# A change to a kernel

A Trainium2 kernel in raw Bass. Each change is traced through the code before it is run; then its result is given, and at the end why.

## The kernel

This version passes the check below. Parts that the changes do not touch are left out, as marked.

~~~python
from contextlib import ExitStack
import concourse.bass as bass
from concourse import mybir
ALU = mybir.AluOpType
ACT = mybir.ActivationFunctionType
F32 = mybir.dt.float32
R32 = mybir.dt.float32r
I32 = mybir.dt.int32
BF16 = mybir.dt.bfloat16
P = 128
SEQS, SEQ, DIM = 2, 512, 512
KT = DIM // P
HEADS, HD = 128, 64
GROUPS, CHUNK = 8, 128
INTER = HEADS * HD
GCH = INTER // GROUPS
HALF = GCH // 2
HH = HALF // HD
NC = SEQ // CHUNK
TT = SEQS * SEQ // P
CONVS = GCH // P + 2
STEPS = 2 * NC
BODIES = SEQS * GROUPS
JOBS = CONVS + 2
NQ = 6
Q_DT, Q_DEC, Q_DR, Q_ECS, Q_CS, Q_CD = range(NQ)
EPS = 1e-5
DT_MIN, DT_MAX = 0.001, 100.0
HIDDEN = 1376
MT = HIDDEN // P
MREST = HIDDEN - MT * P
X_POS = [0, 2, 4, 5, 6, 7, 8, 9]
B_POS, C_POS = 1, 3
X_JOB = [0, 2, 4, 5, 7, 9, 10, 11]
B_JOB, C_JOB, G_JOB, BT_JOB = 1, 3, 6, 8
class Body:
    def __init__(self, n, seq, group):
        self.n, self.seq, self.group = n, seq, group
    def plus(self, d):
        if isinstance(self.n, int):
            return Body(self.n + d, (self.n + d) // GROUPS, (self.n + d) % GROUPS)
        return Body(self.n + d, self.seq, self.group + d)
    def exists(self):
        return not isinstance(self.n, int) or 0 <= self.n < BODIES
    def is_number(self, n):
        return isinstance(self.n, int) and self.n == n
def at(body, s, d):
    s += d
    return body.plus(s // STEPS), s % STEPS
def wait(eng, sem, count):
    if isinstance(count, int) and count <= 0:
        return
    eng.wait_ge(sem, count)
FILL, DRAIN = Body(-1, 0, 0), Body(BODIES, 0, 0)
# ... lines 55 to 67 left out
def build(nc, x, w_conv, w_gate, w_out, w_dt, conv_p, norm_p, head_p, consts, w1q, w1s, w3q, w3s,
# ... lines 69 to 71 left out
    cs_d = nc.dram_tensor("cs_d", (TT, HEADS, CHUNK), F32).ap()
    hp_d = nc.dram_tensor("hp_d", (SEQS, 2 * GROUPS, P, NQ, NC, HH), F32).ap()
    mamba_d = nc.dram_tensor("mamba_d", (TT, P, DIM), F32).ap()
    with ExitStack() as ctx:
        def sem(name):
            return ctx.enter_context(nc.semaphore(name))
        def alloc(stack, name, shape, dt=F32):
            return stack.enter_context(nc.sbuf_tensor(name, [P] + shape, dt))
# ... lines 80 to 83 left out
        main = ExitStack()
# ... lines 85 to 94 left out
        cw = alloc(main, "cw", [CONVS, 5])
        nw = alloc(main, "nw", [8])
        gate_hi = [alloc(main, f"gate_hi{h}", [KT, HALF], R32) for h in range(2)]
        gate_lo = [alloc(main, f"gate_lo{h}", [KT, HALF], R32) for h in range(2)]
        raw_o = alloc(main, "raw_o", [DIM])
        xt = alloc(main, "xt", [8, SEQ])
        gm = alloc(main, "gm", [NC, CHUNK])
        b_tok = alloc(main, "b_tok", [NC, P])
        gate2 = alloc(main, "gate2", [2, HALF])
        lm = alloc(main, "lm", [HH, CHUNK])
        cs_row = alloc(main, "cs_row", [HH, CHUNK])
        hp = [alloc(main, f"hp{h}", [NQ, NC, HH]) for h in range(2)]
        xdt = alloc(main, "xdt", [2, HALF])
        rstd_in = alloc(main, "rstd_in", [2, NC])
        rstd = alloc(main, "rstd", [NC])
        neg_half = alloc(main, "neg_half", [8])
        four_eps = alloc(main, "four_eps", [1])
        pre = ExitStack()
        x_in = alloc(pre, "x_in", [TT, DIM])
        stage = alloc(pre, "stage", [2 * GROUPS, NQ, NC, HH])
# ... lines 115 to 155 left out
        bank = [ctx.enter_context(nc.psum_tensor(f"bank{i}", [P, 512], F32)) for i in range(8)]
        ps_a, ps_g, ps_t, ps_yoff, ps_ydiag, ps_s, ps_o = bank[0:2], *bank[2:8]
# ... lines 158 to 172 left out
        qt_tr = sem("qt_tr")
        qt_ev = sem("qt_ev")
        cs_out = sem("cs_out")
        hp_out = sem("hp_out")
        init_p = sem("init_p")
        rawc_in = [sem(f"rawc_in{i}") for i in range(2)]
        rawg_in = sem("rawg_in")
        rawo_in = sem("rawo_in")
        hp_in = [sem(f"hp_in{i}") for i in range(2)]
        row_in = sem("row_in")
        whi_c, whi_g, whi_o = sem("whi_c"), sem("whi_g"), sem("whi_o")
        wn_o = sem("wn_o")
        wlo_c, wlo_g, wlo_o = sem("wlo_c"), sem("wlo_g"), sem("wlo_o")
        a_done = sem("a_done")
        a_free = sem("a_free")
        cw_half = sem("cw_half")
        cw_done, nw_done = sem("cw_done"), sem("nw_done")
        tap0 = sem("tap0")
        taps = sem("taps")
# ... lines 192 to 204 left out
        y_done = sem("y_done")
# ... lines 206 to 215 left out
        ylo_done = sem("ylo_done")
        o_done = sem("o_done")
        part0_done = sem("part0_done")
        part_done = sem("part_done")
        zero_done = sem("zero_done")
        acc_done = sem("acc_done")
        gate_done = sem("gate_done")
        tg_done = sem("tg_done")
        g2_done = sem("g2_done")
        seg_done = sem("seg_done")
        exp_done = sem("exp_done")
        sc_done = sem("sc_done")
        mamba_out = sem("mamba_out")
        q_in = [sem(f"q_in{i}") for i in range(3)]
        sh_in = sem("sh_in")
        nib_done = [sem(f"nib_done{i}") for i in range(3)]
        val_done = [sem(f"val_done{i}") for i in range(3)]
        fhi_done = [sem(f"fhi_done{i}") for i in range(3)]
        flo_done = [sem(f"flo_done{i}") for i in range(3)]
# ... lines 235 to 246 left out
        N_CHAIN_ACT = 3 * SEQS + 1 + TT
        def store_out(sp, t):
            sp.wait_ge(r2_done, t + 1)
            sp.dma_start(out_t[t], fh[:, t % 2, :]).then_inc(o_out[t % 2], 16)
        @block.sync
        def _(sp):
# ... lines 253 to 261 left out
            def load_conv(body, pos):
                wait(sp, wlo_c, CONVS * body.n + pos - 1)
                sp.dma_start(raw_c[:, pos % 2, :], w_conv[body.group, pos]).then_inc(rawc_in[pos % 2], 16)
            def load_gate(body, pos):
                wait(sp, wlo_g, 8 * body.n + pos)
                sp.dma_start(raw_g[:, :], w_gate[body.group, pos]).then_inc(rawg_in, 16)
            def load_out(body, pos):
                wait(sp, wlo_o, 8 * body.n + pos)
                sp.dma_start(raw_o[:, :], w_out[body.group, pos]).then_inc(rawo_in, 16)
            def load_hp(body, h):
                wait(sp, t_done, STEPS * (body.n - 1) + NC * h + NC)
                wait(sp, xd_done, STEPS * (body.n - 1) + NC * h + NC)
                sp.dma_start(hp[h][:, :, :, :], hp_d[body.seq, 2 * body.group + h]).then_inc(hp_in[h], 16)
            def load_row(body, s):
                wait(sp, seg_done, HH * (STEPS * body.n + s))
                sp.dma_start(cs_row[:, :, :],
                             cs_d[NC * body.seq + s % NC,
                                  bass.ds(2 * HH * body.group + HH * (s // NC), HH), :].partition_broadcast(P)
                             ).then_inc(row_in, 16)
            def step(body, s):
                for bd, pos in conv_pieces(*at(body, s, 1)) + late_pieces(*at(body, s, 1)):
                    if bd.exists() and not (bd.is_number(0) and pos < 2):
                        load_conv(bd, pos)
                bd, pos = gate_piece(*at(body, s, 1))
                if bd.exists() and not (bd.is_number(0) and pos == 0):
                    load_gate(bd, pos)
                bd, pos = out_piece(*at(body, s, 1))
                if bd.exists() and not (bd.is_number(0) and pos == 0):
                    load_out(bd, pos)
                if s == 0 and body.exists():
                    load_hp(body, 1)
                if s == 2 and body.is_number(0):
                    sp.wait_ge(hp_out, 16 * SEQS)
                if s == 5 and body.plus(1).exists() and not body.is_number(-1):
                    load_hp(body.plus(1), 0)
                bd, s2 = at(body, s, 2)
                if bd.exists() and not (bd.is_number(0) and s2 == 0):
                    load_row(bd, s2)
                if s == 2 and body.is_number(GROUPS):
                    sp.wait_ge(acc_done, 4 * GROUPS)
                    sp.dma_start(mamba_d[0:NC].rearrange("t p d -> p t d"), acc[:, :, :]).then_inc(mamba_out, 16)
# ... lines 303 to 315 left out
            def load_up(m, m_rows):
                for i, (wq, ws) in enumerate(((w1q, w1s), (w3q, w3s))):
                    wait(sp, flo_done[i], m)
                    v = [t[:, :].rearrange("p (k j) -> p k j", k=KT)[:, :, 0:m_rows] for t in (q_raw[i], q_s[i])]
                    sp.dma_start(v[0], wq[:, :, bass.ds(m * P, m_rows)]).then_inc(q_in[i], 16)
                    sp.dma_start(v[1], ws[:, :, bass.ds(m * P, m_rows)]).then_inc(q_in[i], 16)
            def load_down(m, m_rows):
                wait(sp, flo_done[2], m)
                sp.dma_start(q_raw[2][0:m_rows, :], w2q[bass.ds(m * P, m_rows), :]).then_inc(q_in[2], 16)
                sp.dma_start(q_s[2][0:m_rows, :], w2s[bass.ds(m * P, m_rows), :]).then_inc(q_in[2], 16)
            def ahead(s):
                if s == 2:
                    sp.wait_ge(a_done, JOBS * (BODIES - 1) + X_JOB[7] + 1)
                    load_up(0, P)
                    load_down(0, P)
                    sp.dma_start(shl[:, :], shifts[0]).then_inc(sh_in, 16)
                    sp.dma_start(shr[:, :], shifts[1]).then_inc(sh_in, 16)
                if s == 5:
                    load_up(1, P)
# ... lines 335 to 337 left out
            def load_q(m, k, rows):
                load_up(m, rows)
                load_down(m - 1, P)
# ... lines 341 to 356 left out
        def _(pe):
            def project(body, pos, job, w):
                pe.wait_ge(wlo_c, CONVS * body.n + pos + 1)
                wait(pe, a_free, JOBS * body.n + job - 1)
                t = slice(body.seq * SEQ, (body.seq + 1) * SEQ)
                split_mm(pe, ps_a[job % 2][:, :], [
                    (conv_hi[w][:, k, :], conv_lo[w][:, k, :], xn_hi[:, k, t], xn_lo[:, k, t])
                    for k in range(KT)]).then_inc(a_done, 1)
            def step(body, s):
# ... lines 366 to 371 left out
                if pv.exists():
                    pe.wait_ge(yg_done, n)
                    wait(pe, xdt_done, n + 1 if body.exists() else n)
                    for k in range(4):
                        mm = pe.transpose(ps_t[:, k * P:(k + 1) * P], yt[:, (s - 1) % 2, k * P:(k + 1) * P],
                                          ident[:, :])
                    mm.then_inc(ty_done, 1)
                c, h = s % NC, s // NC
                if body.exists():
                    if body.is_number(0) and s == 0:
                        pe.wait_ge(qt_ev, NQ * SEQS)
                    wait(pe, t_done, n)
                    pe.wait_ge(xdt_done, n + 1)
                    pe.wait_ge(sc_done, n + 1)
                    for j in range(HH):
                        mm = pe.matmul(ps_ydiag[:, j * HD:(j + 1) * HD], lm[:, j, :],
                                       xdt[:, s % 2, j * HD:(j + 1) * HD], start=True, stop=True)
                    if c > 0:
                        if s == 1:
                            pe.wait_ge(clo_done, body.n + 1)
                        pe.wait_ge(slo_done, 6 * body.n + 3 * h + c)
                        l = slice(c * CHUNK, (c + 1) * CHUNK)
                        mm = split_mm(pe, ps_yoff[:, :], [(c_hi[:, l], c_lo[:, l], state_hi[:, :], state_lo[:, :])])
                    mm.then_inc(y_done, 1)
                bd, k = at(body, s, 5)
                if bd.exists() and k < 2:
                    project(bd, (B_POS, C_POS)[k], (B_JOB, C_JOB)[k], 2)
                if nx.exists() and s == 7:
                    wait(pe, a_free, JOBS * nx.n + BT_JOB - 1)
                    for cc in range(NC):
                        t = slice(cc * CHUNK, (cc + 1) * CHUNK)
                        mm = pe.transpose(ps_a[BT_JOB % 2][:, t], b_t[:, t], ident[:, :])
                    mm.then_inc(a_done, 1)
                bd, s1 = at(body, s, 1)
                if bd.exists():
# ... lines 407 to 409 left out
                    if bd.is_number(0) and s1 == 0:
                        pe.wait_ge(qt_ev, NQ * (SEQS - 1) + 1)
                    wait(pe, g2_done, n)
                    t = slice(bd.seq * SEQ + (s1 % NC) * P, bd.seq * SEQ + (s1 % NC + 1) * P)
# ... lines 414 to 433 left out
                if bd.exists():
                    if s1 % NC == 0:
                        pe.wait_ge(conv_done, CONVS * bd.n + X_POS[4 * (s1 // NC) + 3] + 1)
                    if bd.is_number(0) and s1 == 0:
                        pe.wait_ge(qt_ev, NQ * (SEQS - 1) + 2)
                    wait(pe, ylo_done, n)
                    for k in range(4):
                        mm = pe.transpose(ps_t[:, k * P:(k + 1) * P],
                                          xt[:, 4 * (s1 // NC) + k, (s1 % NC) * P:(s1 % NC + 1) * P], ident[:, :])
                    mm.then_inc(tx_done, 1)
                if nx.exists() and s == 6:
                    pe.wait_ge(conv_done, CONVS * nx.n + C_POS + 1)
# ... lines 446 to 478 left out
            def up(m, k, rows, b, i):
                t = slice(b * SEQ, (b + 1) * SEQ)
                pe.wait_ge(flo_done[i], m + 1)
                wait(pe, fm_done, 2 * m - 2 + b)
                mm = split_mm(pe, bank[4 * k + 2 * b + i][0:rows, :], [
                    (up_hi[i][k][:, kk, 0:rows], up_lo[i][k][:, kk, 0:rows], xn_hi[:, kk, t], xn_lo[:, kk, t])
                    for kk in range(KT)])
                if i == 1:
                    mm.then_inc(up_done, 1)
            def ahead(s):
                if s == 5:
                    pe.wait_ge(a_free, JOBS * (BODIES - 1) + X_JOB[7] + 1)
                    up(0, 0, P, 0, 0)
                if s == 6:
                    up(0, 0, P, 0, 1)
                if s == 7:
                    pe.wait_ge(g2_done, STEPS * BODIES)
                    up(0, 0, P, 1, 0)
            over_bodies(pe, step, ahead)
            up(0, 0, P, 1, 1)
            pe.wait_ge(acc_done, 4 * BODIES)
            def tile(m, k, rows):
                for b in range(SEQS):
                    for i in range(2):
                        up(m, k, rows, b, i)
            over_tiles(pe, tile)
            rows = [P] * MT + [MREST]
            for t in range(TT):
# ... lines 507 to 510 left out
                for m, r in enumerate(rows):
# ... lines 512 to 515 left out
                    for i, (a, b) in enumerate(((h_hi, w2_hi), (h_hi, w2_lo), (h_lo, w2_hi))):
                        mm = pe.matmul(bank[4 + t % 4][:, :], a[0:r, m, o], b[0:r, m, :],
                                       start=(m == 0 and i == 0), stop=(m == MT and i == 2))
                mm.then_inc(dn_done, 1)
        @block.scalar
        def _(act):
            def step(body, s):
                n = STEPS * body.n + s
                pp, s2 = at(body, s, -2)
                if pp.exists() and s2 < NC:
                    if pp.is_number(0) and s2 == 0:
                        act.wait_ge(hp_out, 16 * SEQS)
                    act.wait_ge(o_done, n - 1)
                    wait(act, acc_done, NC * (pp.n - 1) + s2 + 1)
                    act.activation(part[:, s2, :], ps_o[:, :], ACT.Copy).then_inc(part0_done, 1)
                if s == 0 and body.exists():
                    act.wait_ge(conv_done, CONVS * body.n + C_POS + 1)
                    wait(act, y_done, n)
                    act.activation(c_hi[:, :], c_t[:, :], ACT.Copy).then_inc(chi_done, 1)
                weights(body, s)
                work(body, s)
            def conv_weights(pieces):
                for bd, pos in pieces:
                    if bd.exists():
                        w = conv_slot(pos)
                        act.wait_ge(rawc_in[pos % 2], 16 * ((CONVS // 2) * bd.n + pos // 2 + 1))
                        wait(act, a_done, conv_slot_uses(bd, pos))
                        act.activation(conv_hi[w][:, :, :], raw_c[:, pos % 2, :].rearrange("p (k j) -> p k j", k=KT),
                                       ACT.Copy).then_inc(whi_c, 1)
            def weights(body, s):
                conv_weights(conv_pieces(body, s))
                bd, pos = gate_piece(body, s)
                if bd.exists():
                    act.wait_ge(rawg_in, 16 * (8 * bd.n + pos + 1))
                    wait(act, gate_done, STEPS * (bd.n - 1) + NC * (pos // 4) + NC)
                    act.activation(gate_hi[pos // 4][:, pos % 4, :], raw_g[:, :], ACT.Copy).then_inc(whi_g, 1)
                bd, pos = out_piece(body, s)
                if bd.exists():
                    if bd.is_number(0) and pos == 0:
                        act.wait_ge(xnt_done, TT)
                    if bd.is_number(0) and pos == 4:
                        act.wait_ge(cs_out, 16)
                        act.wait_ge(qt_tr, NQ * SEQS)
                    act.wait_ge(rawo_in, 16 * (8 * bd.n + pos + 1))
                    if pos == 0:
                        act.wait_ge(nw_done, bd.n + 1)
                    act.activation(raw_o[:, :], raw_o[:, :], ACT.Copy, scale=nw[:, pos:pos + 1]).then_inc(wn_o, 1)
                    act.wait_ge(wn_o, 8 * bd.n + pos + 1)
                    wait(act, o_done, STEPS * (bd.n - 1) + NC * (pos // 4) + NC)
                    act.activation(wout_hi[pos // 4][:, pos % 4, :], raw_o[:, :], ACT.Copy).then_inc(whi_o, 1)
            def last_tap(bd, pos, job):
                ci = CONVS * bd.n + pos
                if pos == 0:
                    act.wait_ge(cw_done, bd.n + 1)
                act.wait_ge(a_done, JOBS * bd.n + job + 1)
                wait(act, conv_done, ci - 1)
                act.activation(z[:, pos % 2, :], ps_a[job % 2][:, :], ACT.Identity, scale=cw[:, pos, 3:4],
                               bias=cw[:, pos, 4:5]).then_inc(tap0, 1)
            def sigmoid(bd, pos):
                ci = CONVS * bd.n + pos
                act.wait_ge(taps, 3 * (ci + 1))
                wait(act, conv_done, ci)
                act.activation(sig[:, :], z[:, pos % 2, :], ACT.Tanh).then_inc(th_done, 1)
                act.wait_ge(th_done, ci + 1)
                act.activation(sig[:, :], sig[:, :], ACT.Copy, bias=1.0).then_inc(sig_done, 1)
            def work(body, s):
                n = STEPS * body.n + s
                pv, ps = at(body, s, -1)
                if pv.exists() and ps % NC < NC - 1:
                    act.wait_ge(s_done, 6 * pv.n + 3 * (ps // NC) + ps % NC + 1)
                    wait(act, y_done, n)
                    act.activation(state_hi[:, :], state[:, :], ACT.Copy).then_inc(shi_done, 1)
                cb, k = at(body, s, 5)
                if cb.exists():
                    last_tap(cb, X_POS[k], X_JOB[k])
                if pv.exists():
                    act.wait_ge(ty_done, n)
                    wait(act, o_done, n - 1)
                    act.activation(y_hi[:, :, :], ps_t[:, :].rearrange("p (k j) -> p k j", k=4),
                                   ACT.Copy).then_inc(yhi_done, 1)
                if pv.exists():
                    act.wait_ge(yg_done, n)
                    wait(act, sq_done, n - 1)
                    wait(act, rv_done, 3 * (4 * pv.n + max(ps - NC, 0)))
                    act.activation(junk[:, :], yt[:, (s - 1) % 2, :], ACT.Square,
                                   scale=GCH ** -0.5,
                                   accum_out=rstd_in[:, ps // NC, ps % NC:ps % NC + 1]).then_inc(sq_done, 1)
                if cb.exists():
                    if k in (1, 2):
                        sigmoid(cb, (B_POS, C_POS)[k - 1])
                    sigmoid(cb, X_POS[k])
                if cb.exists() and k == 1:
                    last_tap(cb, C_POS, C_JOB)
                bd, s1 = at(body, s, 1)
                if bd.exists():
                    act.wait_ge(seg_done, HH * (n + 2))
                    act.activation(lm[:, :, :], lm[:, :, :], ACT.Exp).then_inc(exp_done, 1)
                    act.wait_ge(gate_done, n + 2)
                    wait(act, yg_done, n)
                    act.activation(gate2[:, s1 % 2, :], ps_g[:, :], ACT.Tanh, scale=0.5).then_inc(tg_done, 1)
                if cb.exists() and k == 0:
                    last_tap(cb, B_POS, B_JOB)
                if not body.is_number(-1):
                    conv_weights(late_pieces(body, s))
            for t in range(TT):
                act.wait_ge(xnt_done, t + 1)
                act.activation(xn_hi[:, :, t * P:(t + 1) * P],
                               ps_a[t % 2][:, :].rearrange("p (k j) -> p k j", k=KT), ACT.Copy).then_inc(xnhi_done, 1)
            act.wait_ge(wdt_in, 16)
            act.activation(wdt_hi[:, :, :], wdt_raw[:, :, :], ACT.Copy).then_inc(wdt_s, 1)
            weights(FILL, 2)
            weights(FILL, 3)
            half = [slice(NC * b, NC * (b + 1)) for b in range(SEQS)]
            for b in range(SEQS):
                act.wait_ge(dtp_done, b + 1)
                act.activation(qt[Q_DEC][:, half[b], :].rearrange("p c l -> p (c l)"), (ps_s, ps_o)[b][:, :],
                               ACT.Abs, bias=heads[:, 0:1]).then_inc(pa, 1)
            for b in range(SEQS):
                act.wait_ge(pa, b + 1)
                act.activation(qt[Q_DR][:, half[b], :], qt[Q_DEC][:, half[b], :], ACT.Exp, scale=-1.0).then_inc(pa, 1)
            for b in range(SEQS):
                act.wait_ge(pa, SEQS + b + 1)
                act.activation(qt[Q_ECS][:, half[b], :], qt[Q_DR][:, half[b], :], ACT.Ln, bias=1.0).then_inc(pa, 1)
            conv_weights(late_pieces(FILL, 3))
            weights(FILL, 4)
            work(FILL, 3)
            act.wait_ge(pd, 4 * SEQS + TT)
            act.dma_start(cs_d.rearrange("t h l -> h t l"), qt[Q_CS][:, :, :]).then_inc(cs_out, 16)
            act.activation(qt[Q_ECS][:, :, :], qt[Q_CS][:, :, :], ACT.Exp).then_inc(pa, 1)
            for c in range(TT):
                act.activation(qt[Q_DEC][:, c, :], qt[Q_CS][:, c, :], ACT.Exp, bias=qt[Q_CS][:, c, CHUNK - 1:CHUNK],
                               scale=-1.0).then_inc(pa, 1)
            weights(FILL, 5)
            work(FILL, 4)
            for b in range(SEQS):
                if b:
                    for s in (5, 6):
                        weights(FILL, s + 1)
                        work(FILL, s)
                    act.wait_ge(hp_out, 16 * b)
                for q in range(NQ):
                    i = NQ * b + q
                    act.wait_ge(qt_tr, i + 1)
                    act.activation(stage[:, :, q, :, :].rearrange("p u c h -> p c u h"),
                                   qt_bank[q][:, :].rearrange("p (c u h) -> p c u h", c=NC, h=HH),
                                   ACT.Copy).then_inc(qt_ev, 1)
                act.wait_ge(qt_ev, NQ * (b + 1))
                act.dma_start(hp_d[b].rearrange("u p q c h -> p u (q c h)"),
                              stage[:, :, :, :, :].rearrange("p u q c h -> p u (q c h)")).then_inc(hp_out, 16)
            work(FILL, 7)
            def unpack(m, k, rows, parts):
                for i in parts:
                    act.wait_ge(val_done[i], m + 1)
                    if i < 2:
                        wait(act, up_done, 2 * m - 2)
                        act.activation(up_hi[i][k][:, :, 0:rows],
                                       q_s[i][:, :].rearrange("p (k j) -> p k j", k=KT)[:, :, 0:rows],
                                       ACT.Copy).then_inc(fhi_done[i], 1)
                    else:
                        act.activation(w2_hi[0:rows, m, :], q_s[i][0:rows, :], ACT.Copy).then_inc(fhi_done[i], 1)
            def ahead(s):
                if s == 3:
                    act.wait_ge(conv_done, CONVS * BODIES)
                    act.wait_ge(wlo_g, 8 * BODIES)
                if s in (3, 4):
                    unpack(0, 0, P, UP[s - 3:s - 2])
                if s == 7:
                    unpack(1, 1, P, UP)
# ... lines 684 to 686 left out
            def hidden(m, k, rows):
                for b in range(SEQS):
                    act.wait_ge(up_done, 2 * m + b + 1)
                    wait(act, fm_done, 2 * m + b - 1)
                    act.activation(fa[0:rows, b, :], bank[4 * k + 2 * b][0:rows, :], ACT.Silu).then_inc(fs_done, 1)
                for b in range(SEQS):
                    act.wait_ge(fm_done, 2 * m + b + 1)
                    act.activation(h_hi[0:rows, m, b * SEQ:(b + 1) * SEQ], fh[0:rows, b, :],
                                   ACT.Copy).then_inc(hhi_done, 1)
            staggered(act, unpack, hidden)
            for t in range(TT):
# ... lines 698 to 703 left out
        def _(dve):
            def step(body, s):
# ... lines 706 to 716 left out
                    dve.tensor_copy(nw[:, :], nw_all[:, nx.group, :]).then_inc(nw_done, 1)
                if body.exists():
                    dve.wait_ge(tx_done, n + 1)
                    if c == 0:
                        dve.wait_ge(hp_in[h], 16 * (body.n + 1))
                    wait(dve, y_done, n - 1)
                    wait(dve, xd_done, n - 1)
                    dve.tensor_tensor(by_head(xdt[:, s % 2, :]), by_head(ps_t[:, :]), column(hp[h], Q_DT, c),
                                      ALU.mult).then_inc(xdt_done, 1)
                pv, ps = at(body, s, -1)
                pc, ph = ps % NC, ps // NC
                if pv.exists() and pc < NC - 1:
                    si = 6 * pv.n + 3 * ph + pc
                    dve.wait_ge(st_done, si + 1)
                    wait(dve, slo_done, si)
                    wait(dve, shi_done, si)
                    if pc == 0:
                        wait(dve, sd_done, 4 * pv.n + 2 * ph)
                        dve.tensor_copy(state[:, :], ps_s[:, :]).then_inc(s_done, 1)
# ... lines 736 to 738 left out
                def conv(bd, pos, job):
                    ci = CONVS * bd.n + pos
                    dve.wait_ge(tap0, ci + 1)
                    for d in range(1, 4):
                        if d > 1:
                            dve.wait_ge(taps, 3 * ci + d - 1)
                        ins = dve.scalar_tensor_tensor(z[:, pos % 2, d:SEQ], ps_a[job % 2][:, 0:SEQ - d],
                                                       cw[:, pos, 3 - d:4 - d], z[:, pos % 2, d:SEQ],
                                                       ALU.mult, ALU.add)
                        ins.then_inc(taps, 1)
                    dve.wait_ge(taps, 3 * ci + 3)
                    dve.sem_inc(a_free, 1)
# ... lines 751 to 764 left out
                if s == 7 and nx.exists():
                    dve.wait_ge(a_done, JOBS * nx.n + G_JOB + 1)
                    wait(dve, sc_done, n + 1)
                    dve.tensor_tensor(gm[:, :, :], ps_a[G_JOB % 2][:, :].rearrange("p (c l) -> p c l", c=NC),
                                      mask[:, :].unsqueeze(1).broadcast_to((P, NC, CHUNK)), ALU.mult
                                      ).then_inc(a_free, 1)
                if pv.exists() and pc < NC - 1:
                    dve.wait_ge(shi_done, si + 1)
                    wait(dve, y_done, n)
                    dve.tensor_tensor(state_lo[:, :], state[:, :], state_hi[:, :].bitcast(F32),
                                      ALU.subtract).then_inc(slo_done, 1)
                if cb.exists():
                    conv(cb, X_POS[k], X_JOB[k])
                if pv.exists():
                    dve.wait_ge(yhi_done, n)
                    wait(dve, o_done, n - 1)
                    dve.tensor_tensor(y_lo[:, :, :], ps_t[:, :].rearrange("p (k j) -> p k j", k=4),
                                      y_hi[:, :, :].bitcast(F32), ALU.subtract).then_inc(ylo_done, 1)
                if body.exists():
                    dve.wait_ge(y_done, n + 1)
                    wait(dve, ty_done, n - 1)
                    wait(dve, sq_done, n - 1)
                    if c == 0:
                        dve.tensor_copy(yt[:, s % 2, :], ps_ydiag[:, :]).then_inc(t_done, 1)
                    else:
                        t0 = 6 * body.n + 3 * h + c
                        dve.tensor_tensor(by_head(yt[:, s % 2, :]), by_head(ps_yoff[:, :]),
                                          column(hp[h], Q_ECS, c), ALU.mult).then_inc(t0_done, 1)
                        dve.wait_ge(t0_done, t0)
                        dve.tensor_tensor(yt[:, s % 2, :], ps_ydiag[:, :], yt[:, s % 2, :], ALU.add
                                          ).then_inc(t_done, 1)
                bd, s1 = at(body, s, 1)
                if bd.exists():
                    c1, h1 = s1 % NC, s1 // NC
                    if c1 == 0:
                        dve.wait_ge(hp_in[h1], 16 * (bd.n + 1))
                    dve.wait_ge(row_in, 16 * (n + 2))
                    wait(dve, y_done, n + 1)
                    for j in range(HH):
                        dve.tensor_scalar(lm[:, j, :], cs_row[:, j, :], hp[h1][:, Q_CS, c1, j:j + 1], 0.0,
                                          ALU.subtract, ALU.min).then_inc(seg_done, 1)
                    if s in (4, 5) and isinstance(body.n, int) and body.n % GROUPS == 0:
                        if body.n:
                            dve.wait_ge(mamba_out, 16)
                        else:
                            dve.wait_ge(hp_out, 16 * SEQS)
                        dve.memset(acc[:, 2 * s - 8:2 * s - 6, :], 0.0).then_inc(zero_done, 1)
                if pp.exists() and s2 >= NC:
                    dve.wait_ge(part_done, NC * pp.n + c2 + 1)
                    dve.wait_ge(rv_done, 3 * (NC * pp.n + c2 + 1))
                    dve.wait_ge(zero_done, 2 * (pp.seq + 1))
                    wait(dve, acc_done, NC * pp.n + c2)
                    dve.scalar_tensor_tensor(acc[:, c2, :], part[:, c2, :], rstd[:, c2:c2 + 1],
                                             acc[:, c2, :], ALU.mult, ALU.add).then_inc(acc_done, 1)
                if cb.exists() and k == 1:
                    conv(cb, C_POS, C_JOB)
                if bd.exists():
                    dve.wait_ge(exp_done, n + 2)
                    if s1 == 0:
                        dve.wait_ge(a_free, JOBS * bd.n + G_JOB + 1)
                    dve.tensor_tensor(lm[:, :, :], lm[:, :, :], gm[:, c1, :].unsqueeze(1).broadcast_to((P, HH, CHUNK)),
                                      ALU.mult).then_inc(sc_done, 1)
                    dve.wait_ge(tg_done, n + 2)
                    dve.scalar_tensor_tensor(gate2[:, s1 % 2, :], gate2[:, s1 % 2, :], 1.0, ps_g[:, :], ALU.add,
                                             ALU.mult).then_inc(g2_done, 1)
            for b in range(SEQS):
                for t in range(NC * b, NC * b + NC):
                    dve.wait_ge(x_in_s[t], 16)
                    dve.bn_stats(bn[:, t, :], x_in[:, t, :]).then_inc(bn_done, 1)
                for t in range(NC * b, NC * b + NC):
                    dve.wait_ge(bn_done, NC * b + t + 1)
                    dve.bn_aggr(mv[:, t, :], bn[:, t, :]).then_inc(bn_done, 1)
            for b in range(SEQS):
                dve.wait_ge(lnr_done, 2 * b + 2)
                for t in range(NC * b, NC * b + NC):
                    dve.tensor_scalar(x_in[:, t, :], x_in[:, t, :], mv[:, t, 0:1], ln_r[:, t:t + 1], ALU.subtract,
                                      ALU.mult).then_inc(xn_done, 1)
            dve.wait_ge(small_in, 16 * 5)
            dve.tensor_scalar(cw_all[:, :, :, :], cw_all[:, :, :, :], 0.5, None, ALU.mult).then_inc(cw_half, 1)
            dve.memset(ones[:, :], 1.0).then_inc(pd, 1)
            for t in range(TT):
                dve.wait_ge(xnhi_done, t + 1)
                o = slice(t * P, (t + 1) * P)
                dve.tensor_tensor(xn_lo[:, :, o], ps_a[t % 2][:, :].rearrange("p (k j) -> p k j", k=KT),
                                  xn_hi[:, :, o].bitcast(F32), ALU.subtract).then_inc(xnlo_done, 1)
            dve.wait_ge(wdt_s, 1)
            dve.tensor_tensor(wdt_lo[:, :, :], wdt_raw[:, :, :], wdt_hi[:, :, :].bitcast(F32),
                              ALU.subtract).then_inc(wdtlo_s, 1)
            step(FILL, 2)
            n_pd = 1
# ... lines 855 to 866 left out
            for b in range(SEQS):
                dve.wait_ge(pd, 2 + SEQS + b)
                dve.tensor_scalar(qt[Q_DT][:, half[b], :], qt[Q_DT][:, half[b], :], DT_MIN, DT_MAX, ALU.max,
                                  ALU.min).then_inc(pd, 1)
            n_pd += SEQS
            dve.wait_ge(pd, n_pd)
            dve.tensor_scalar(qt[Q_CD][:, :, :], qt[Q_DT][:, :, :], heads[:, 2:3], None, ALU.mult).then_inc(pd, 1)
            n_pd += 1
            dve.wait_ge(pd, n_pd)
# ... lines 876 to 896 left out
            def unpack(m, k, rows, parts):
                for i in parts:
                    dve.wait_ge(q_in[i], 32 * (m + 1))
                    if i < 2:
                        cols = [t[:, :].rearrange("p (k j) -> p k j", k=KT)[:, :, 0:rows] for t in (q_raw[i], q_s[i])]
                        dve.tensor_scalar(cols[0][0:64], cols[0][0:64], 4, None,
                                          ALU.arith_shift_right).then_inc(nib_done[i], 1)
                        dve.tensor_scalar(cols[0][64:128], cols[0][64:128], 28, 28, ALU.logical_shift_left,
                                          ALU.arith_shift_right).then_inc(nib_done[i], 1)
                    else:
                        cols = [q_raw[i][0:rows, :], q_s[i][0:rows, :]]
                        if isinstance(m, int) and m == 0:
                            dve.wait_ge(sh_in, 32)
                        dve.tensor_tensor(cols[0], cols[0], shl[0:rows, :], ALU.logical_shift_left).then_inc(nib_done[i], 1)
                        dve.wait_ge(nib_done[i], 2 * m + 1)
                        dve.tensor_tensor(cols[0], cols[0], shr[0:rows, :], ALU.arith_shift_right).then_inc(nib_done[i], 1)
                for i in parts:
                    cols = ([t[:, :].rearrange("p (k j) -> p k j", k=KT)[:, :, 0:rows] for t in (q_raw[i], q_s[i])]
                            if i < 2 else [q_raw[i][0:rows, :], q_s[i][0:rows, :]])
                    dve.wait_ge(nib_done[i], 2 * m + 2)
                    dve.tensor_tensor(cols[1], cols[0], cols[1], ALU.mult).then_inc(val_done[i], 1)
            def ahead(s):
                if s in (3, 4):
                    unpack(0, 0, P, UP[s - 3:s - 2])
                if s == 7:
                    unpack(1, 1, P, UP)
            over_bodies(dve, step, ahead)
            unpack(0, 0, P, DOWN)
            def hidden(m, k, rows):
                for b in range(SEQS):
                    dve.wait_ge(fs_done, 2 * m + b + 1)
                    wait(dve, hlo_done, 2 * m + b - 1)
                    dve.tensor_tensor(fh[0:rows, b, :], bank[4 * k + 2 * b + 1][0:rows, :], fa[0:rows, b, :],
                                      ALU.mult).then_inc(fm_done, 1)
# ... lines 931 to 947 left out
            def conv_weights(pieces):
                for bd, pos in pieces:
                    if bd.exists():
                        w = conv_slot(pos)
                        pool.wait_ge(whi_c, CONVS * bd.n + pos + 1)
                        pool.wait_ge(rawc_in[pos % 2], 16 * ((CONVS // 2) * bd.n + pos // 2 + 1))
                        wait(pool, a_done, conv_slot_uses(bd, pos))
                        pool.tensor_tensor(conv_lo[w][:, :, :],
                                           raw_c[:, pos % 2, :].rearrange("p (k j) -> p k j", k=KT),
                                           conv_hi[w][:, :, :].bitcast(F32), ALU.subtract).then_inc(wlo_c, 1)
            def weights(body, s):
                conv_weights(conv_pieces(body, s))
                bd, pos = gate_piece(body, s)
                if bd.exists():
                    pool.wait_ge(whi_g, 8 * bd.n + pos + 1)
                    pool.tensor_tensor(gate_lo[pos // 4][:, pos % 4, :], raw_g[:, :],
                                       gate_hi[pos // 4][:, pos % 4, :].bitcast(F32), ALU.subtract).then_inc(wlo_g, 1)
                bd, pos = out_piece(body, s)
                if bd.exists():
                    pool.wait_ge(whi_o, 8 * bd.n + pos + 1)
                    pool.tensor_tensor(wout_lo[pos // 4][:, pos % 4, :], raw_o[:, :],
                                       wout_hi[pos // 4][:, pos % 4, :].bitcast(F32), ALU.subtract).then_inc(wlo_o, 1)
            def step(body, s):
                n = STEPS * body.n + s
                c, h = s % NC, s // NC
                if body.exists():
                    pool.wait_ge(xdt_done, n + 1)
                    wait(pool, st_done, 6 * body.n + 3 * h + c)
                    if c == 0:
                        pool.wait_ge(hp_in[h], 16 * (body.n + 1))
                    pool.tensor_tensor(by_head(xw[:, :]), by_head(xdt[:, s % 2, :]), column(hp[h], Q_DEC, c),
                                       ALU.mult).then_inc(xw_done, 1)
                    wait(pool, tadd_done, n)
                    pool.tensor_tensor(by_head(xd[:, :]), by_head(xdt[:, s % 2, :]), column(hp[h], Q_DR, c),
                                       ALU.mult).then_inc(xd_done, 1)
                    if c in (1, 2):
                        pool.wait_ge(slo_done, 6 * body.n + 3 * h + c)
                        pool.tensor_tensor(by_head(state[:, :]), by_head(state[:, :]), column(hp[h], Q_CD, c),
                                           ALU.mult).then_inc(sd_done, 1)
                weights(body, s)
                work(body, s)
            def work(body, s):
                n = STEPS * body.n + s
                def silu(bd, pos, dst):
                    pool.wait_ge(sig_done, CONVS * bd.n + pos + 1)
                    pool.tensor_tensor(dst, z[:, pos % 2, :], sig[:, :], ALU.mult).then_inc(conv_done, 1)
                cb, k = at(body, s, 5)
                if cb.exists() and k in (1, 2):
                    if k == 1:
                        wait(pool, a_done, JOBS * (cb.n - 1) + BT_JOB + 1)
                    else:
                        wait(pool, clo_done, cb.n)
                    silu(cb, (B_POS, C_POS)[k - 1], (b_t, c_t)[k - 1][:, :])
                if cb.exists():
                    wait(pool, tx_done, STEPS * (cb.n - 1) + NC * (k // 4) + NC)
                    silu(cb, X_POS[k], xt[:, k, :])
                if body.exists():
                    pool.wait_ge(t_done, n + 1)
                    pool.wait_ge(xd_done, n + 1)
                    pool.tensor_tensor(yt[:, s % 2, :], yt[:, s % 2, :], xd[:, :], ALU.add).then_inc(tadd_done, 1)
                    pool.wait_ge(g2_done, n + 1)
                    pool.wait_ge(tadd_done, n + 1)
                    pool.tensor_tensor(yt[:, s % 2, :], yt[:, s % 2, :], gate2[:, s % 2, :], ALU.mult).then_inc(yg_done, 1)
                    if s == 0:
                        pool.wait_ge(chi_done, body.n + 1)
                        wait(pool, y_done, n)
                        pool.tensor_tensor(c_lo[:, :], c_t[:, :], c_hi[:, :].bitcast(F32),
                                           ALU.subtract).then_inc(clo_done, 1)
                pv, ps = at(body, s, -1)
                if pv.exists() and ps >= NC:
                    r = 4 * pv.n + ps - NC
                    cc = slice(ps - NC, ps - NC + 1)
                    pool.wait_ge(sq_done, n)
                    wait(pool, acc_done, r - NC + 2)
                    pool.tensor_tensor(rstd[:, cc], rstd_in[:, 0, cc], rstd_in[:, 1, cc], ALU.add).then_inc(rv_done, 1)
                    pool.wait_ge(rv_done, 3 * r + 1)
                    pool.tensor_tensor(rstd[:, cc], rstd[:, cc], four_eps[:, :], ALU.add).then_inc(rv_done, 1)
                    pool.wait_ge(rv_done, 3 * r + 2)
                    pool.tensor_tensor(rstd[:, cc], rstd[:, cc], neg_half[:, 0:1], ALU.pow).then_inc(rv_done, 1)
                if not body.is_number(-1):
                    conv_weights(late_pieces(body, s))
# ... lines 1029 to 1035 left out
            def unpack(m, k, rows, parts):
                for i in parts:
                    pool.wait_ge(fhi_done[i], m + 1)
                    if i < 2:
                        v = q_s[i][:, :].rearrange("p (k j) -> p k j", k=KT)[:, :, 0:rows]
                        pool.tensor_tensor(up_lo[i][k][:, :, 0:rows], v, up_hi[i][k][:, :, 0:rows].bitcast(F32),
                                           ALU.subtract).then_inc(flo_done[i], 1)
                    else:
                        pool.tensor_tensor(w2_lo[0:rows, m, :], q_s[i][0:rows, :], w2_hi[0:rows, m, :].bitcast(F32),
                                           ALU.subtract).then_inc(flo_done[i], 1)
            def ahead(s):
                if s in (3, 4):
                    unpack(0, 0, P, UP[s - 3:s - 2])
                if s == 7:
                    unpack(1, 1, P, UP)
# ... lines 1051 to 1053 left out
            def hidden(m, k, rows):
                for b in range(SEQS):
                    t = slice(b * SEQ, (b + 1) * SEQ)
                    pool.wait_ge(hhi_done, 2 * m + b + 1)
                    pool.tensor_tensor(h_lo[0:rows, m, t], fh[0:rows, b, :], h_hi[0:rows, m, t].bitcast(F32),
                                       ALU.subtract).then_inc(hlo_done, 1)
# ... lines 1060 to 1063 left out
N_CHAIN_DVE = 4 * SEQS + TT + 3
def split_mm(pe, dst, terms):
    for i, (a_hi, a_lo, b_hi, b_lo) in enumerate(terms):
        pe.matmul(dst, a_hi, b_hi, start=(i == 0), stop=False)
        pe.matmul(dst, a_hi, b_lo, start=False, stop=False)
        mm = pe.matmul(dst, a_lo, b_hi, start=False, stop=(i == len(terms) - 1))
    return mm
def by_head(ap):
    return ap.rearrange("p (h d) -> p h d", d=HD)
def column(hp, q, c):
    return hp[:, q, c, :].unsqueeze(2).broadcast_to((P, HH, HD))
def conv_slot(pos):
    return 2 if pos in (B_POS, C_POS) else X_POS.index(pos) % 2
def conv_slot_uses(body, pos):
    if pos == B_POS:
        return JOBS * (body.n - 1) + C_JOB + 1
    if pos == C_POS:
        return JOBS * body.n + B_JOB + 1
    k = X_POS.index(pos)
    return JOBS * body.n + X_JOB[k - 2] + 1 if k >= 2 else JOBS * (body.n - 1) + X_JOB[k + 6] + 1
def conv_pieces(body, s):
    bd, k = at(body, s, 6)
    return [(bd, X_POS[k])] + ([(bd, B_POS)] if k == 0 else [])
def late_pieces(body, s):
    bd, k = at(body, s, 6)
    return [(bd, C_POS)] if k == 1 else []
def gate_piece(body, s):
    return at(body, s, 5)
def out_piece(body, s):
    return at(body, s, 3)
def over_tiles(eng, tile, first=1):
    if first == 1:
        tile(1, 1, P)
    with eng.Fori(1, MT // 2) as i:
        for k in range(2):
            tile(i * 2 + k, k, P)
    tile(MT, MT % 2, MREST)
UP, DOWN = (0, 1), (2,)
def staggered(eng, unpack, hidden):
    hidden(0, 0, P)
    with eng.Fori(1, MT // 2) as i:
        for k in range(2):
            unpack(i * 2 + k, k, P, UP)
            unpack(i * 2 + (k - 1), 1 - k, P, DOWN)
            hidden(i * 2 + (k - 1), 1 - k, P)
    unpack(MT, MT % 2, MREST, UP)
    unpack(MT - 1, (MT - 1) % 2, P, DOWN)
    hidden(MT - 1, (MT - 1) % 2, P)
    unpack(MT, MT % 2, MREST, DOWN)
    hidden(MT, MT % 2, MREST)
def kernel(**inputs):
# ... lines 1115 to 1124 left out
    def conv_order(x, b, c, axis):
        parts = np.split(x, 8, axis)
        return np.concatenate([parts[0], b, parts[1], c] + parts[2:], axis)
# ... lines 1128 to 1140 left out
    def up(w, s):
        q = w.reshape(HIDDEN, KT, 64).transpose(2, 1, 0)
        sc = s.reshape(HIDDEN, KT, 2).transpose(2, 1, 0)
        return (np.broadcast_to(q[None], (2, 64, KT, HIDDEN)).reshape(P, KT, HIDDEN),
                np.broadcast_to(sc[:, None], (2, 64, KT, HIDDEN)).reshape(P, KT, HIDDEN))
# ... lines 1146 to 1157 left out
    for name, v in ins.items():
        arrays[name + "_dram"] = v = keep(v)
        args[name] = nc.dram_tensor(name + "_dram", v.shape, mybir.dt.from_np(v.dtype), kind="ExternalInput").ap()
    args["out"] = nc.dram_tensor("out_dram", (SEQS, SEQ, DIM), F32, kind="ExternalOutput").ap()
# ... lines 1162 to 1164 left out
~~~

## The check

Each version is built for the chip and then run in the instruction-level simulator with its race detector on. The run must end, and the outputs must be finite and agree with the reference within bounds. A version can fail by a data race, a semaphore race, a deadlock, NaN or inf, wrong values, a read of memory that it has not written, or a refusal by the build. The simulator fills memory that was never written with NaN and refuses most reads of bytes that still belong to an earlier tile.

## Change 1, to the kernel above

~~~diff
--- before.py
+++ after.py
@@ -101,8 +101,7 @@
         gm = alloc(main, "gm", [NC, CHUNK])
         b_tok = alloc(main, "b_tok", [NC, P])
         gate2 = alloc(main, "gate2", [2, HALF])
-        lm = alloc(main, "lm", [HH, CHUNK])
-        cs_row = alloc(main, "cs_row", [HH, CHUNK])
+        lm = [alloc(main, f"lm{i}", [HH, CHUNK]) for i in range(2)]
         hp = [alloc(main, f"hp{h}", [NQ, NC, HH]) for h in range(2)]
         xdt = alloc(main, "xdt", [2, HALF])
         rstd_in = alloc(main, "rstd_in", [2, NC])
@@ -222,7 +221,6 @@
         gate_done = sem("gate_done")
         tg_done = sem("tg_done")
         g2_done = sem("g2_done")
-        seg_done = sem("seg_done")
         exp_done = sem("exp_done")
         sc_done = sem("sc_done")
         mamba_out = sem("mamba_out")
@@ -273,8 +271,8 @@
                 wait(sp, xd_done, STEPS * (body.n - 1) + NC * h + NC)
                 sp.dma_start(hp[h][:, :, :, :], hp_d[body.seq, 2 * body.group + h]).then_inc(hp_in[h], 16)
             def load_row(body, s):
-                wait(sp, seg_done, HH * (STEPS * body.n + s))
-                sp.dma_start(cs_row[:, :, :],
+                wait(sp, y_done, STEPS * body.n + s - 1)
+                sp.dma_start(lm[s % 2][:, :, :],
                              cs_d[NC * body.seq + s % NC,
                                   bass.ds(2 * HH * body.group + HH * (s // NC), HH), :].partition_broadcast(P)
                              ).then_inc(row_in, 16)
@@ -384,7 +382,7 @@
                     pe.wait_ge(xdt_done, n + 1)
                     pe.wait_ge(sc_done, n + 1)
                     for j in range(HH):
-                        mm = pe.matmul(ps_ydiag[:, j * HD:(j + 1) * HD], lm[:, j, :],
+                        mm = pe.matmul(ps_ydiag[:, j * HD:(j + 1) * HD], lm[s % 2][:, j, :],
                                        xdt[:, s % 2, j * HD:(j + 1) * HD], start=True, stop=True)
                     if c > 0:
                         if s == 1:
@@ -532,8 +530,20 @@
                     act.wait_ge(conv_done, CONVS * body.n + C_POS + 1)
                     wait(act, y_done, n)
                     act.activation(c_hi[:, :], c_t[:, :], ACT.Copy).then_inc(chi_done, 1)
+                decay(body, s)
                 weights(body, s)
                 work(body, s)
+            def decay(body, s):
+                bd, s1 = at(body, s, 1)
+                if bd.exists():
+                    n, c1, h1 = STEPS * body.n + s, s1 % NC, s1 // NC
+                    if c1 == 0:
+                        act.wait_ge(hp_in[h1], 16 * (bd.n + 1))
+                    act.wait_ge(row_in, 16 * (n + 2))
+                    for j in range(HH):
+                        e = act.activation(lm[s1 % 2][:, j, :], lm[s1 % 2][:, j, :], ACT.Exp,
+                                           bias=hp[h1][:, Q_CS, c1, j:j + 1])
+                    e.then_inc(exp_done, 1)
             def conv_weights(pieces):
                 for bd, pos in pieces:
                     if bd.exists():
@@ -608,8 +618,6 @@
                     last_tap(cb, C_POS, C_JOB)
                 bd, s1 = at(body, s, 1)
                 if bd.exists():
-                    act.wait_ge(seg_done, HH * (n + 2))
-                    act.activation(lm[:, :, :], lm[:, :, :], ACT.Exp).then_inc(exp_done, 1)
                     act.wait_ge(gate_done, n + 2)
                     wait(act, yg_done, n)
                     act.activation(gate2[:, s1 % 2, :], ps_g[:, :], ACT.Tanh, scale=0.5).then_inc(tg_done, 1)
@@ -658,10 +666,11 @@
                     act.wait_ge(qt_tr, i + 1)
                     act.activation(stage[:, :, q, :, :].rearrange("p u c h -> p c u h"),
                                    qt_bank[q][:, :].rearrange("p (c u h) -> p c u h", c=NC, h=HH),
-                                   ACT.Copy).then_inc(qt_ev, 1)
+                                   ACT.Copy, scale=-1.0 if q == Q_CS else 1.0).then_inc(qt_ev, 1)
                 act.wait_ge(qt_ev, NQ * (b + 1))
                 act.dma_start(hp_d[b].rearrange("u p q c h -> p u (q c h)"),
                               stage[:, :, :, :, :].rearrange("p u q c h -> p u (q c h)")).then_inc(hp_out, 16)
+            decay(FILL, 7)
             work(FILL, 7)
             def unpack(m, k, rows, parts):
                 for i in parts:
@@ -795,14 +804,7 @@
                                           ).then_inc(t_done, 1)
                 bd, s1 = at(body, s, 1)
                 if bd.exists():
-                    c1, h1 = s1 % NC, s1 // NC
-                    if c1 == 0:
-                        dve.wait_ge(hp_in[h1], 16 * (bd.n + 1))
-                    dve.wait_ge(row_in, 16 * (n + 2))
-                    wait(dve, y_done, n + 1)
-                    for j in range(HH):
-                        dve.tensor_scalar(lm[:, j, :], cs_row[:, j, :], hp[h1][:, Q_CS, c1, j:j + 1], 0.0,
-                                          ALU.subtract, ALU.min).then_inc(seg_done, 1)
+                    c1 = s1 % NC
                     if s in (4, 5) and isinstance(body.n, int) and body.n % GROUPS == 0:
                         if body.n:
                             dve.wait_ge(mamba_out, 16)
@@ -822,8 +824,9 @@
                     dve.wait_ge(exp_done, n + 2)
                     if s1 == 0:
                         dve.wait_ge(a_free, JOBS * bd.n + G_JOB + 1)
-                    dve.tensor_tensor(lm[:, :, :], lm[:, :, :], gm[:, c1, :].unsqueeze(1).broadcast_to((P, HH, CHUNK)),
-                                      ALU.mult).then_inc(sc_done, 1)
+                    dve.scalar_tensor_tensor(lm[s1 % 2][:, :, :], lm[s1 % 2][:, :, :], 1.0,
+                                             gm[:, c1, :].unsqueeze(1).broadcast_to((P, HH, CHUNK)),
+                                             ALU.min, ALU.mult).then_inc(sc_done, 1)
                     dve.wait_ge(tg_done, n + 2)
                     dve.scalar_tensor_tensor(gate2[:, s1 % 2, :], gate2[:, s1 % 2, :], 1.0, ps_g[:, :], ALU.add,
                                              ALU.mult).then_inc(g2_done, 1)
~~~

### Trace

1. Hunks in order.
   - `lm` becomes two buffers `lm0`, `lm1` of [HH, CHUNK], and `cs_row` goes.
   - Semaphore `seg_done` goes.
   - `load_row` now waits on `y_done` and writes `lm[s % 2]`.
   - The PE ydiag matmul reads `lm[s % 2]`.
   - ACT gains `decay`, called before `weights`. It waits on `hp_in` and `row_in`, runs 8 Exp with bias from hp, and increments `exp_done`.
   - The old Exp and its `seg_done` wait leave `work`.
   - The Q_CS evacuation is scaled by -1.
   - `decay(FILL, 7)` is added before `work(FILL, 7)`.
   - DVE loses the subtract/min block with its waits on `hp_in`, `row_in` and `y_done`.
   - The DVE product becomes min 1, then mult by `gm`.

2. Space and shapes. GCH is 1024, HALF 512, HH 8. One [8, 128] F32 buffer is 4096 bytes. Before there were `lm` and `cs_row`; now there are `lm0` and `lm1`. The sum is unchanged. All operands of `decay` are SBUF. The bias is a [P, 1] column, which an ACTIVATE takes. The DVE op has two SBUF tensors that start at partition 0. Legal.

3. Does the sign hold? The old value was min(row - col, 0), then exp. The new one is exp(row + (-col)), then min with 1. `stage` holds -cs only for q == Q_CS, and the rows come from `cs_d`, which is written from `qt[Q_CS]` without negation. The printed readers of hp's Q_CS are only the removed block and `decay`. Finite results agree.

4. Can exp overflow? At the masked entries row - col may be positive, and its size depends on `heads` and dt, which are not printed. If exp gives inf, `ALU.min` with 1.0 gives 1 and the masked `gm` multiplies it, so nothing non-finite reaches an output. An intermediate inf remains a possibility that the printed lines cannot settle.

5. Is overwriting `lm` safe? Let m be the global step. Row m goes into lm[m % 2], last read by PE at step m-2. The y increment of that step brings `y_done` to m-1, which is exactly the wait `STEPS * body.n + s - 1`. For m=2 the wait is 1; for m=127 it is 126. DVE's write of row m-2 precedes that PE read through `sc_done`. No data race on these bytes.

6. May SP replace hp while ACT still reads it? `load_hp` waits on `t_done` of the half's last step. That follows `y_done`, which follows `sc_done`, which follows `exp_done` of the same step. ACT's last read of that hp half is in that Exp. The added reader is covered.

7. Removed DVE waits. The `hp_in` wait is repeated at `if c == 0` before xdt. The `y_done` wait at n+1 guarded the single lm, and the two buffers replace it. DVE still waits for `exp_done` n+2 before its product. The 8 Exp are on one engine and on disjoint columns. The last one increments, and ScalarE is strict FIFO, so its completion covers the earlier ones.

8. Deadlock? ACT `decay` at step n needs row n+1. SP issues that in step n-1 after y of step n-1. That y needs ACT work only up to step n-1, whose row n came from SP step n-2. At body 0, hp[1] is loaded at s=0 and first wanted by `decay` at s=3. No cycle appears in the printed lines.

9. How many row loads can be in flight on `row_in`? Formerly row m waited for `seg_done` HH*m. DVE reached that only after row m-1 had been consumed, so `row_in` had already reached 16*m. Now row m waits only for y of step m-2, which needs row m-2. Where step m-2 has c=0, nothing in `load_row` itself requires row m-1 to have landed. Does another SP wait supply it?

10. Middle trip, SP step n. `load_gate` for global piece n+6 waits for `wlo_g` >= n+6, meaning piece n+5 was split. ACT makes that piece's hi part in `weights` of step n, after `decay` of step n has passed `row_in` >= 16*(n+2). So row n+1 has landed before SP reaches `load_row` for row n+2. In mid-kernel the loads are serialised after all.

11. First trips. At SP step (FILL, 7) `load_row` gets body 0, s2=1, and its wait count is 0, which `wait` drops. Row 0 is excluded from `step` and is loaded in the left-out prologue. The gate wait there is for piece 5: `wlo_g` >= 5, piece 4, from `weights(FILL, 7)`. ACT runs `weights(FILL, s + 1)` for s=6 before `decay(FILL, 7)`, so this wait does not imply that row 0 has landed. The out load waits for `wlo_o` >= 3, whose piece 2 also belongs to `weights(FILL, 7)`. Old row 1 waited for `seg_done` 8. That order is gone, and rows 0 and 1 may be in flight together.

12. What does ACT then see? `decay(FILL, 7)` waits for `row_in` >= 16, and row 1's DMA increments the same semaphore. The Trainium skill's DMA page says that a DMA's 16 increments come from engines finishing independently, and that two DMAs in flight on one semaphore let the count fill early while the first has not fully landed. Being on one SP queue does not order completion. ACT may then read parts of lm0 before row 0's data. The left-out prologue would have to wait for row 0, for example on `row_in` itself, to prevent this; it is not shown.

13. Last trips. Gate loads end at n=121 and out loads at n=123. At SP step 124, no conv, gate or out piece exists for body 16. `load_row` for row 126 waits for `y_done` >= 125. PE step 124 has c=0, so it skips `slo_done`, and its printed waits reach ACT only through step 123. Row 125, issued in SP step 123, is first awaited by `decay` at step 124. So rows 125 and 126 may again be open together against `row_in` >= 16*126. For row 127, y of step 125 needs `slo_done`, hence `shi_done` from ACT after `decay`, so that one is ordered. PE lines 366-371 and the placement of `ahead` in over_bodies are not printed.

14. Weighing. The unordered increments at the prologue (rows 0 and 1) and again near the end (rows 125 and 126) exist independently of timing. The first is met at the very first `row_in` wait. An intermediate inf is only possible, and the first Exp that could make one comes after that wait. The forecast is a semaphore race on `row_in`: a wait that increments of two different row loads can meet.

Verdict before the run: it fails with a semaphore race (chance of passing: 13 in 100).

### Result

The version produced NaN or inf.

~~~text
NonfiniteError: dt.float32@lm0_set:[[1024, 128], [1, 128]]_acted has 2045 nonfinite elements, 12.481689453125%
~~~

## Trying a fix

Step 4 left this open: `decay`'s Exp fills lm0 with inf where row - col is large, before `ALU.min`; 2045 of one head's 128 by 128 entries, 12.48 percent. Abs first bounds the exponent, keeping `-cs`. Steps 11 to 13 name a second hazard, `row_in`; a `seg_done` wait mends it.

~~~diff
--- before.py
+++ after.py
@@ -222,4 +222,5 @@
         tg_done = sem("tg_done")
         g2_done = sem("g2_done")
+        seg_done = sem("seg_done")
         exp_done = sem("exp_done")
         sc_done = sem("sc_done")
@@ -273,4 +274,5 @@
             def load_row(body, s):
                 wait(sp, y_done, STEPS * body.n + s - 1)
+                wait(sp, seg_done, HH * (STEPS * body.n + s))
                 sp.dma_start(lm[s % 2][:, :, :],
                              cs_d[NC * body.seq + s % NC,
@@ -542,7 +544,9 @@
                     act.wait_ge(row_in, 16 * (n + 2))
                     for j in range(HH):
-                        e = act.activation(lm[s1 % 2][:, j, :], lm[s1 % 2][:, j, :], ACT.Exp,
-                                           bias=hp[h1][:, Q_CS, c1, j:j + 1])
-                    e.then_inc(exp_done, 1)
+                        act.activation(lm[s1 % 2][:, j, :], lm[s1 % 2][:, j, :], ACT.Abs,
+                                       bias=hp[h1][:, Q_CS, c1, j:j + 1]).then_inc(seg_done, 1)
+                    act.wait_ge(seg_done, HH * (n + 2))
+                    act.activation(lm[s1 % 2][:, :, :], lm[s1 % 2][:, :, :], ACT.Exp,
+                                   scale=-1.0).then_inc(exp_done, 1)
             def conv_weights(pieces):
                 for bd, pos in pieces:
~~~

Exp now sees at most zero, so it cannot overflow. Where `gm` keeps entries, row - col should be nonpositive, so the negated Abs restores it. Each Abs increments `seg_done`, and Exp waits for all eight. Row m+1 is issued only after row m's Abs, so `row_in` increments stay apart. The remaining risks are the decay's sign, which rests on left-out lines, and step 127's longer use of lm1 against later buffers. Chance of passing: 83 in 100.

The patched version passed the check.

The run confirms the Abs repair: no entry is nonfinite and the outputs agree, so the sign guess about left-out lines held. The patched version was not run on a chip. The message says "nonfinite", not inf. The patch cures the fault with another ScalarE pass and brings `seg_done` back. The `seg_done` wait in `load_row`, not tested alone, holds each row load until the row before it has been read. By step 10 that order already held in mid-kernel, so the wait matters only in the windows of steps 11 to 13. One `row_in` per buffer would keep the counts apart without it.

## Why change 1 failed

The rule comes from the check, which rejects NaN or inf in an activation's result even if a later instruction clamps it. Before the change `ALU.subtract, ALU.min` against 0.0 kept Exp's argument nonpositive. On a chip the overflow itself likely does no harm, since the code clamps to 1 and then multiplies by `gm`. The changed kernel was not run on a chip either.

The trace in hindsight. Step 4 reached the place and dropped it. It said that "nothing non-finite reaches an output" and left an intermediate inf as something "the printed lines cannot settle", and step 14 then ranked it below the race. The check lists NaN or inf as a failure, and the message shows that an intermediate result is inspected, so the later clamp is no defence. The printed code pointed to overflow: the old kernel put `ALU.min` before Exp, the new one puts it after, and dt may reach `DT_MAX` = 100.0. The exact magnitude depends on the inputs, but a clamp moved past an exponential deserved the first rank.

The `row_in` finding in steps 11 to 13 is a separate hazard that the failing run did not report. Step 14's "exist independently of timing" overstates it, because both windows were argued from printed waits alone. The patched version closes both with its `seg_done` wait, so its pass does not show whether the race was real.

To carry over. When a change moves a clamp from before an exponential to after it, bound the unclamped argument over masked elements too, because this check rejects an infinity in an activation's output even if the next instruction removes it.
